# A change to a kernel

A Trainium2 kernel in raw Bass. Each change is traced through the code before it is run; then its result is given, and at the end why.

## The inputs

From the reference program:

~~~python
kernel_name = 'mk_perceiver_d4_seqx_r4_7a2e2a'
~~~

The reference program's inputs, by name, type and shape:

~~~text
x: float32 [8, 64, 256]
ctx_1024: float32 [8, 1601, 256]
mask_BxS2_if1: int32 [8, 1601]
L0_xattn_gamma_media: float32 [256]
L0_xattn_beta_media: float32 [256]
L0_xattn_gamma_lat: float32 [256]
L0_xattn_beta_lat: float32 [256]
L0_xattn_Wq: float32 [256, 1024]
L0_xattn_bq: float32 [1024]
L0_xattn_Wkv: float32 [256, 2048]
L0_xattn_bkv: float32 [2048]
L0_xattn_Wo: float32 [1024, 256]
L0_xattn_bo: float32 [256]
L0_attn_ln1_w: float32 [4, 256]
L0_attn_ln1_b: float32 [4, 256]
L0_attn_attn_w: float32 [4, 256, 768]
L0_attn_attn_b: float32 [4, 768]
L0_attn_aproj_w: float32 [4, 256, 256]
L0_attn_aproj_b: float32 [4, 256]
L0_attn_ln2_w: float32 [4, 256]
L0_attn_ln2_b: float32 [4, 256]
L0_attn_fc_w: float32 [4, 256, 1024]
L0_attn_fc_b: float32 [4, 1024]
L0_attn_mproj_w: float32 [4, 1024, 256]
L0_attn_mproj_b: float32 [4, 256]
L0_ffn_gate_w: float32 [256, 8]
L0_ffn_gate_b: float32 [8]
L0_ffn_sw1: float32 [1, 256, 512]
L0_ffn_sb1: float32 [1, 512]
L0_ffn_sw2: float32 [1, 256, 256]
L0_ffn_sb2: float32 [1, 256]
L0_ffn_rw1: float32 [8, 256, 512]
L0_ffn_rb1: float32 [8, 512]
L0_ffn_rw2: float32 [8, 256, 256]
L0_ffn_rb2: float32 [8, 256]
L1_xattn_Wq: float32 [256, 256]
L1_xattn_Wk: float32 [256, 256]
L1_xattn_Wv: float32 [256, 256]
L1_xattn_Wo: float32 [256, 256]
L1_attn_Wq: float32 [256, 256]
L1_attn_Wk: float32 [256, 64]
L1_attn_Wv: float32 [256, 64]
L1_attn_Wo: float32 [256, 256]
L1_ffn_router_kernel_DE: float32 [256, 8]
L1_ffn_kernel_gating_EDF: float32 [8, 256, 512]
L1_ffn_kernel_up_EDF: float32 [8, 256, 512]
L1_ffn_kernel_down_EFD: float32 [8, 512, 256]
L2_xattn_Wq: float32 [256, 256]
L2_xattn_Wo: float32 [256, 256]
L2_attn_Wq: float32 [256, 256]
L2_attn_Wk: float32 [256, 256]
L2_attn_Wv: float32 [256, 256]
L2_attn_Wff: float32 [256, 256]
L2_attn_bff: float32 [256]
L2_ffn_switch_w: float32 [256, 8]
L2_ffn_switch_b: float32 [8]
L2_ffn_w1: float32 [8, 256, 1024]
L2_ffn_b1: float32 [8, 1024]
L2_ffn_w2: float32 [8, 1024, 256]
L2_ffn_b2: float32 [8, 256]
L3_xattn_Wq: float32 [256, 256]
L3_xattn_bq: float32 [256]
L3_xattn_Wk: float32 [256, 256]
L3_xattn_bk: float32 [256]
L3_xattn_Wv: float32 [256, 256]
L3_xattn_bv: float32 [256]
L3_xattn_Wo: float32 [256, 256]
L3_xattn_bo: float32 [256]
L3_attn_Wd: float32 [2, 256, 64]
L3_attn_bd: float32 [2, 64]
L3_attn_Wi: float32 [2, 256, 64]
L3_attn_bi: float32 [2, 64]
L3_attn_A_log: float32 [2, 64]
L3_attn_Wo: float32 [2, 64, 256]
L3_attn_bo: float32 [2, 256]
L3_attn_Ws: float32 [2, 64, 256]
L3_attn_bs: float32 [2, 256]
L3_attn_gamma: float32 [256]
L3_attn_beta: float32 [256]
L3_ffn_rw: float32 [8, 256]
L3_ffn_rb: float32 [8]
L3_ffn_w1: float32 [8, 256, 1024]
L3_ffn_b1: float32 [8, 1024]
L3_ffn_w2: float32 [8, 1024, 256]
L3_ffn_b2: float32 [8, 256]
L3_ffn_sw1: float32 [256, 1024]
L3_ffn_sb1: float32 [1024]
L3_ffn_sw2: float32 [1024, 256]
L3_ffn_sb2: float32 [256]
~~~

## The kernel

This version passes the check below. Parts that the changes do not touch are left out, as marked.

~~~python
from contextlib import ExitStack
import numpy as np
import concourse.bass as bass
from concourse import mybir
F32 = mybir.dt.float32
F32R = mybir.dt.float32r
I32 = mybir.dt.int32
ALU = mybir.AluOpType
ACT = mybir.ActivationFunctionType
AX = mybir.AxisListType
ds = bass.ds
P = 128
B, S, D = 8, 64, 256
N = B * S
T = N // P
K2 = D // P
# ... lines 17 to 25 left out
LAYERS = 4
# ... lines 27 to 39 left out
ROWS = dict(bo0=D, aproj_b=LAYERS * D, mproj_b=LAYERS * D, gate_b=E, switch_b=E, router_b=E, bff2=D, bo3=D)
# ... lines 41 to 46 left out
def program(nc, A, out):
    with ExitStack() as ctx:
        def sb(name, shape, dt=F32):
            return ctx.enter_context(nc.sbuf_tensor(name, shape, dt))
        def sem(name):
            return ctx.enter_context(nc.semaphore(name))
# ... lines 53 to 59 left out
        hT = sb("hT", [P, K2, N])
# ... lines 61 to 74 left out
        w1 = [sb(f"w1_{i}", [P, K2, 1024]) for i in range(2)]
        w2 = [sb(f"w2_{i}", [P, 8, D]) for i in range(2)]
# ... lines 77 to 115 left out
        THREE = (("hi", "hi"), ("hi", "lo"), ("lo", "hi"))
# ... lines 117 to 120 left out
        stage_done = sem("stage_done")
        inputs_loaded = sem("inputs_loaded")
        stored = sem("stored")
        ones_ready = sem("ones_ready")
        ln_var, ln_std, ln_norm, ln_turned, ln_kept = (sem(n) for n in ("ln_var", "ln_std", "ln_norm", "ln_turned",
                                                                        "ln_kept"))
        wp_loaded = [sem("wp_loaded0"), sem("wp_loaded1")]
        ffn_w = [sem("ffn_w0"), sem("ffn_w1")]
        hid_psum, silu_ready, hid_ready = sem("hid_psum"), sem("silu_ready"), sem("hid_ready")
        y_psum, y_used = sem("y_psum"), sem("y_used")
        x0_loaded = sem("x_weights_loaded")
        bulk_loaded = [sem(f"bulk_loaded{i}") for i in range(6)]
        latent_keys_loaded = sem("latent_keys_loaded")
        lw_loaded = sem("layer_weights_loaded")
        def ln_dve(dve, s, n, src, dst, scale=None, bias=None):
# ... lines 136 to 146 left out
            for t in range(T):
                dve.tensor_scalar(dst[:, t, :], src[:, t, :], ln_mv[:, t, 0:1], ln_rs[:, t:t + 1],
                                  ALU.subtract, ALU.mult).then_inc(ln_norm, 1)
            for half in range(2):
                w = slice(half * 2 * P, (half + 1) * 2 * P)
                dve.wait_ge(ln_turned, 2 * n + half + 1)
                if scale is None:
                    ins = dve.tensor_copy(hT[:, 1, w], ps[:, 2 * half + 1, 0:2 * P])
                else:
                    ins = dve.tensor_scalar(hT[:, 1, w], ps[:, 2 * half + 1, 0:2 * P], scale(1), bias(1),
                                            ALU.mult, ALU.add)
            ins.then_inc(ln_kept, 1)
        def ln_act(act, s, n, scale=None, bias=None, then=ACT.Exp):
# ... lines 160 to 165 left out
            for half in range(2):
                w = slice(half * 2 * P, (half + 1) * 2 * P)
                act.wait_ge(ln_turned, 2 * n + half + 1)
                if scale is None:
                    act.activation(hT[:, 0, w], ps[:, 2 * half, 0:2 * P], ACT.Copy)
                else:
                    act.activation(hT[:, 0, w], ps[:, 2 * half, 0:2 * P], ACT.Identity, bias=bias(0), scale=scale(0))
# ... lines 173 to 175 left out
            pe.wait_ge(stage_done, s)
            for t in range(T):
                pe.wait_ge(ln_norm, 4 * n + t + 1)
                for k in range(K2):
                    ins = pe.transpose(ps[:, 2 * (t // 2) + k, (t % 2) * P:(t % 2 + 1) * P],
                                       src[:, t, k * P:(k + 1) * P], ident)
                if t % 2:
                    ins.then_inc(ln_turned, 1)
        def own(v):
            return v.bitcast(F32)
# ... lines 186 to 193 stand in the diff
        ffn_w2 = {"lo": w_rounded[:, 2 * W1N:3 * W1N].rearrange("p (k n) -> p k n", k=8),
                  "hi": w_rounded[:, 3 * W1N:4 * W1N].rearrange("p (k n) -> p k n", k=8)}
# ... lines 196 to 233 stand in the diff
                    for n, (i, h_) in enumerate(terms):
                        ins = pe.matmul(bank(4 + t, D), ffn_h[h_][:, m, t * P:(t + 1) * P], ffn_w2[i][:, m, :],
                                        start=False, stop=(m == nh - 1 and n == 2))
# ... lines 237 to 258 stand in the diff
                dve.tensor_tensor(acc[:, t, :], bank(4 + t, D), acc[:, t, :], ALU.add).then_inc(y_used, 1)
            dve.drain()
        MSEM = [sem("moe_" + n) for n in ("logits_psum", "shifted", "exp", "cw_ready", "cwT_psum", "cwT_ready",
                                          "base_psum", "w1_split", "w2_split", "x_high", "x_split", "w1_high",
                                          "w2_high")]
        class Moe:
            def __init__(self, name, experts, nh, func, glu, router, rbias, rule, b1, b2, m0, c0, h0, g0, loads0):
                self.m0 = m0
                self.name, self.experts, self.nh, self.func, self.glu = name, experts, nh, func, glu
                self.router, self.rbias, self.rule, self.b1, self.b2 = router, rbias, rule, b1, b2
                self.c0, self.h0, self.g0, self.loads0 = c0, h0, g0, loads0
                (self.logits_ready, self.shifted, self.expd, self.cw_ready, self.cwT_psum, self.cwT_ready,
                 self.base_psum, self.w1_split, self.w2_split, self.x_high, self.x_split, self.w1_high,
# ... lines 272 to 283 left out
                self.hT = {"hi": hT_hi, "lo": hT_lo}
                self.w1 = ({"hi": a_hi, "lo": a_lo}, {"hi": b_hi, "lo": b_lo})
                self.w2 = ({"hi": c_hi, "lo": c_lo}, {"hi": d_hi, "lo": d_lo})
                self.hid = {"hi": hid_hi, "lo": hid_lo}
# ... lines 288 to 295 left out
            def first_layer(self, e, part):
                return self.w1[e % 2][part][:, :, 0:self.width]
            def second_layer(self, e, part):
                return self.w2[e % 2][part][:, 0:self.nh, :]
            def sp(self, sp, sources):
                sp.wait_ge(y_psum, 4 * self.c0)
                for e in range(self.experts):
# ... lines 303 to 305 left out
                    ffn_load(sp, e % 2, *sources(e, e % 2))
# ... lines 307 to 319 left out
            def pe(self, pe, s):
                pe.wait_ge(stage_done, s)
                for t in range(T):
# ... lines 323 to 325 left out
                    for k in range(K2):
                        ins = pe.matmul(o, hT[:, k, t * P:(t + 1) * P], routers[:, self.router, k, :],
# ... lines 328 to 330 left out
                for e in range(self.experts):
                    c, h, g, loads = self.counts(e)
                    nh, w, w2 = self.nh, self.w1[e % 2], self.w2[e % 2]
                    depth = 2 if self.glu else 4
                    pe.wait_ge(self.w1_split, self.m0 + e + 1)
                    for j in range(nh):
                        pe.wait_ge(hid_ready, h + (j - depth + 1))
                        for bk, m in ((2 * (j % 2), j), (2 * (j % 2) + 1, nh + j)) if self.glu else ((j % 4, j),):
                            for n, (ii, jj) in enumerate(THREE):
                                for k in range(K2):
                                    ins = pe.matmul(bank(bk), w[ii][:, k, m * P:(m + 1) * P], self.hT[jj][:, k, :],
                                                    start=(n == 0 and k == 0), stop=(n == 2 and k == K2 - 1))
                        ins.then_inc(hid_psum, 1)
# ... lines 344 to 349 left out
                    for m in range(nh):
                        pe.wait_ge(hid_ready, h + (m + 1))
                        for t in range(T):
                            if m == 0:
                                pe.wait_ge(y_used, 4 * c - 4 + t + 1)
                            for n, (ii, jj) in enumerate(THREE):
                                ins = pe.matmul(bank(4 + t, D), self.hid[ii][:, m, t * P:(t + 1) * P],
                                                w2[jj][:, m, :], start=(m == 0 and n == 0),
                                                stop=(m == nh - 1 and n == 2))
                            if m == nh - 1:
                                ins.then_inc(y_psum, 1)
            def act_weights(self, act, e):
                c, h, g, loads = self.counts(e)
                act.wait_ge(ffn_w[e % 2], 48 * loads)
                act.activation(self.first_layer(e, "hi"), w1[e % 2][:, :, 0:self.width], ACT.Copy)\
                    .then_inc(self.w1_high, 1)
                act.activation(self.second_layer(e, "hi"), w2[e % 2][:, 0:self.nh, :], ACT.Copy)\
                    .then_inc(self.w2_high, 1)
            def dve_weights(self, dve, e):
                dve.wait_ge(self.w1_high, self.m0 + e + 1)
                dve.tensor_tensor(self.first_layer(e, "lo"), w1[e % 2][:, :, 0:self.width],
                                  own(self.first_layer(e, "hi")), ALU.subtract).then_inc(self.w1_split, 1)
                dve.wait_ge(self.w2_high, self.m0 + e + 1)
                dve.tensor_tensor(self.second_layer(e, "lo"), w2[e % 2][:, 0:self.nh, :],
                                  own(self.second_layer(e, "hi")), ALU.subtract).then_inc(self.w2_split, 1)
            def act(self, act, s):
                act.wait_ge(stage_done, s)
                act.activation(self.hT["hi"], hT[:, :, :], ACT.Copy).then_inc(self.x_high, 1)
# ... lines 378 to 383 left out
                for e in range(self.experts):
                    c, h, g, loads = self.counts(e)
                    for j in range(self.nh):
                        bias = dict(bias=self.b1_col(e, j)) if self.b1 else {}
                        act.wait_ge(hid_ready, h + (j - 1))
                        act.wait_ge(hid_psum, h + (j + 1))
# ... lines 390 to 415 left out
            def dve(self, dve, s):
                bc = lambda v: v.unsqueeze(2).to_broadcast([P, T, E])
                dve.wait_ge(stage_done, s)
                dve.wait_ge(self.x_high, self.o + 1)
                dve.tensor_tensor(self.hT["lo"], hT[:, :, :], own(self.hT["hi"]), ALU.subtract)\
# ... lines 421 to 426 left out
                dve.tensor_tensor(self.lg, logits, bc(self.mx), ALU.subtract).then_inc(self.shifted, 1)
# ... lines 428 to 449 left out
                if self.rule == "renormalised":
                    dve.tensor_tensor(self.m2, self.m2, self.mx, ALU.subtract)
# ... lines 452 to 465 left out
                for e in range(self.experts):
                    c, h, g, loads = self.counts(e)
                    for j in range(self.nh):
                        high, low = self.hid["hi"][:, j, :], self.hid["lo"][:, j, :]
# ... lines 470 to 483 left out
                        dve.tensor_tensor(low, full, own(high), ALU.subtract).then_inc(hid_ready, 1)
# ... lines 485 to 488 left out
                    for t in range(T):
                        dve.wait_ge(y_psum, 4 * c + t + 1)
# ... lines 491 to 495 left out
        LNAMES = ("q_psum", "q_ready", "k_psum", "k_ready", "v_psum", "v_ready", "scores_psum", "shifted", "exp",
                  "recip", "normed", "pT_psum", "pT_ready", "o_psum", "oT_ready", "y_psum", "v_zeroed", "row_ready",
                  "row_psum", "mask_ready")
        LSEM = {n: sem("local_" + n) for n in LNAMES}
        class Local:
# ... lines 501 to 548 left out
            def pe(self, pe, s):
# ... lines 550 to 555 left out
                for g in range(K2):
                    for k in range(K2):
                        ins = pe.matmul(bank(g), W[:, 0, k, g * P:(g + 1) * P], hT[:, k, :], start=(k == 0),
# ... lines 559 to 596 left out
            def act_turned(self, act, p):
                act.wait_ge(self.pT_psum, 8 * self.order + p + 1)
                act.activation(self.pT[:, p, :], bank(self.at(p)), ACT.Copy).then_inc(self.pT_ready, 1)
            def act(self, act, s):
                o = self.order
                act.wait_ge(stage_done, s)
                for g in range(K2):
                    act.wait_ge(self.q_psum, 2 * o + g + 1)
                    for hh in range(2):
                        ins = act.activation(self.qbd[:, g, :, hh, :], bank(g).rearrange("p (b q) -> p b q", b=B),
                                             ACT.Copy, scale=const(self.scale)[:, hh:hh + 1])
                    ins.then_inc(self.q_ready, 1)
                act.wait_ge(self.v_zeroed, o + 1)
                for i in range(4):
                    if i % 2 == 0:
                        act.wait_ge(self.v_psum, 2 * o + i // 2 + 1)
                    act.activation(self.v[:, i, :].rearrange("p (a c d) -> p a c d", a=8, d=HD)[:, :, 0:4:3, :],
                                   ps[:, 4 + i // 2, (i % 2) * D:(i % 2 + 1) * D]
                                   .rearrange("p (a c d) -> p a c d", a=8, d=HD), ACT.Copy).then_inc(self.v_ready, 1)
# ... lines 616 to 622 left out
                for g in range(K2):
                    act.wait_ge(self.o_psum, 2 * o + g + 1)
                    for par in range(2):
                        act.activation(self.oT[:, g, :].rearrange("p (i a q) -> p i a q", a=2, q=S)[:, :, par, :],
                                       bank(self.out(g, par), D).rearrange("p (i q) -> p i q", q=S), ACT.Copy)\
# ... lines 628 to 641 left out
            def dve(self, dve, s):
# ... lines 643 to 658 left out
                for p in range(8):
# ... lines 660 to 664 left out
                    dve.tensor_tensor(self.sm[:, p, :].rearrange("p (b k) -> p b k", b=B), scores,
                                      self.mx[:, p, :].unsqueeze(2).to_broadcast([P, B, S]), ALU.subtract)\
# ... lines 667 to 674 left out
        UNIT = [sem("unit_" + n) for n in ("scores_psum", "max_ready", "exp_done", "pT_psum", "pT_by_act",
# ... lines 676 to 678 left out
        class Cross:
# ... lines 680 to 685 left out
            def __init__(self, order, slot, loads, biased, shared):
                self.order, self.slot, self.loads, self.biased, self.shared = order, slot, loads, biased, shared
                self.nj = H // 2
                names = ("weights_split", "q_psum", "q_split", "q_blocks", "ctx_loaded", "x_high", "x_low", "k_psum",
                         "k_high", "k_low", "v_psum", "v_kept", "pv_psum", "pv_copied", "rows_psum", "rows_taken", "oT_final",
                         "y_psum", "v_ones", "k_kept")
                if not XSEM:
                    XSEM.update({n: sem("cross_" + n) for n in names})
# ... lines 694 to 708 left out
                self.xT = {"hi": xhi, "lo": xlo}
                self.q = {"hi": qhi, "lo": qlo}
                self.w = {"hi": whi, "lo": wlo}
# ... lines 712 to 901 left out
                pool.tensor_copy(self.xT["hi"][:, :, a:a + w], self.ctx[:, :, a:a + w]).then_inc(self.x_hi, 1)
            def pool_x_low(self, pool, c):
                pool.drain()
                a, w = self.span(c, "k")
                pool.tensor_tensor(self.xT["lo"][:, :, a:a + w], self.ctx[:, :, a:a + w],
                                   own(self.xT["hi"])[:, :, a:a + w], ALU.subtract).then_inc(self.x_lo, 1)
# ... lines 908 to 936 left out
            def pool(self, pool, s):
# ... lines 938 to 940 left out
                pool.tensor_copy(self.w["hi"], kv)
                pool.drain()
                pool.tensor_tensor(self.w["lo"], kv, own(self.w["hi"]), ALU.subtract).then_inc(self.w_ready, 1)
# ... lines 944 to 970 left out
            def act_k(self, act, b, m, c, at):
# ... lines 972 to 981 left out
                else:
                    act.activation(o, i, ACT.Copy).then_inc(self.k_kept, 1)
# ... lines 984 to 1015 left out
            def act_turn(self, act, J):
                for c in (0, 1):
                    act.wait_ge(self.pT_psum, 4 * J + c + 1)
                    o, i = self.turned(J, c)
                    act.activation(o, i, ACT.Copy).then_inc(self.pT_act, 1)
# ... lines 1021 to 1025 left out
            def act_rows(self, act, b):
                act.wait_ge(self.pv_psum, self.U(b) + 1)
                act.activation(self.acc, bank(6), ACT.Copy).then_inc(self.pv_copied, 1)
# ... lines 1029 to 1053 left out
            def dve_x(self, dve, b, c):
                a, w = self.span(c, "k")
                dve.wait_ge(self.x_hi, 4 * self.U(b) + c + 1)
                dve.tensor_tensor(self.xT["lo"][:, :, a:a + w], self.ctx[:, :, a:a + w],
                                  own(self.xT["hi"])[:, :, a:a + w], ALU.subtract).then_inc(self.x_lo, 1)
            def dve_k(self, dve, c):
# ... lines 1060 to 1062 left out
                for half in range(2):
                    rows_, other = slice(64 * half, 64 * half + 64), slice(64 - 64 * half, 128 - 64 * half)
                    ins = dve.tensor_tensor(self.stacks[other, half, a:a + w], self.kept[n % 2][rows_, 0:w],
                                            own(self.stacks)[rows_, half, a:a + w], ALU.subtract)
# ... lines 1067 to 1086 left out
            def dve(self, dve, s):
# ... lines 1088 to 1090 left out
                for quad in range(4):
# ... lines 1092 to 1098 left out
                    dve.tensor_copy(self.q["hi"][:, quad, :], qf)
                    dve.drain()
                    dve.tensor_tensor(self.q["lo"][:, quad, :], qf, own(self.q["hi"])[:, quad, :], ALU.subtract)\
# ... lines 1102 to 1129 left out
        class First:
# ... lines 1131 to 1137 left out
            def __init__(self):
                self.nj = H0 // 2
                names = ("q_psum", "q_kept", "qp_psum", "qp_copied", "q_split", "var", "std", "norm", "gained",
                         "x_psum", "x_high", "x_low", "rows_psum", "rows_kept", "latents", "affine",
                         "o_psum", "o_taken", "u_psum", "u_kept", "heads_psum", "heads_by_act", "heads_by_dve",
                         "y_psum", "pads")
                (self.q_psum, self.q_kept, self.qp_psum, self.qp_copied, self.q_split, self.var, self.std, self.norm,
                 self.gained, self.x_psum, self.x_hi, self.x_lo, self.rows_psum, self.rows_kept, self.latents,
                 self.affine, self.o_psum, self.o_taken, self.u_psum, self.u_kept, self.oh_psum, self.oh_act, self.oh_dve,
                 self.y_ps, self.pads) = (sem("x0_" + n) for n in names)
# ... lines 1148 to 1154 left out
                self.xT = ({"hi": xs[0], "lo": xs[1]}, {"hi": xs[2], "lo": xs[3]})
# ... lines 1156 to 1169 left out
                self.q = ({"hi": part(0), "lo": part(1)}, {"hi": part(2), "lo": part(3)})
                self.rows = x0
                self.o = hn
            def sp(self, sp, ctx_rows):
                sp.dma_start(self.wq, A["Wq0"].rearrange("(k p) n -> p k n", p=P)).then_inc(x0_loaded, 16)
                self.sp_ctx(sp, ctx_rows, 0)
                sp.dma_start(self.g_row, A["g_media_row"].to_broadcast([P, D])).then_inc(self.affine, 16)
                sp.dma_start(self.wkT, A["Wk0T"].rearrange("(h p) n -> p h n", p=P)).then_inc(x0_loaded, 16)
# ... lines 1178 to 1186 left out
                sp.dma_start(self.wv, A["Wv0"].rearrange("(k p) n -> p k n", p=P)).then_inc(x0_loaded, 16)
                sp.dma_start(self.wo, A["Wo0"].rearrange("(h p) n -> p h n", p=P)).then_inc(x0_loaded, 16)
# ... lines 1189 to 1199 left out
            def pool_pads(self, pool, i):
                for part in ("hi", "lo"):
                    pool.memset(own(self.xT[i][part])[:, :, self.WIDE - 1], 0.0)
                pool.drain().then_inc(self.pads, 1)
            def pool(self, pool):
                self.pool_pads(pool, 0)
                pool.wait_ge(self.affine, 16)
                for b in range(B):
# ... lines 1208 to 1221 left out
                    high, low = (self.q[b % 2][i].rearrange("p k (h q) -> p (k h) q", q=S) for i in ("hi", "lo"))
                    pool.tensor_copy(high, src)
                    pool.drain()
                    pool.tensor_tensor(low, src, own(high), ALU.subtract).then_inc(self.q_split, 1)
# ... lines 1226 to 1280 left out
            def pe(self, pe, s):
                pe.wait_ge(stage_done, s)
                pe.wait_ge(x0_loaded, 32)
                for h in range(H0 + 1):
                    if h < H0:
                        if h >= 2:
                            pe.wait_ge(self.q_kept, h - 1)
                        for k in range(K2):
                            ins = pe.matmul(bank(h % 2), self.wq[:, k, h * P:(h + 1) * P], hT[:, k, :],
# ... lines 1290 to 1304 left out
                for t in range(T):
                    for k in range(K2):
                        ins = pe.transpose(ps[:, t // 2, (t % 2) * D + k * P:(t % 2) * D + (k + 1) * P],
                                           hT[:, k, t * P:(t + 1) * P], ident)
# ... lines 1309 to 1353 left out
            def act_x(self, act, b, i, at):
# ... lines 1355 to 1357 left out
                act.activation(self.xT[b % 2]["hi"][:, f, a:a + w], bank(at, w), ACT.Copy).then_inc(self.x_hi, 1)
            def act_turn(self, act, J, c):
                tiles = self.TURNS[c]
                act.wait_ge(self.pT_psum, 4 * J + c + 1)
                act.activation(self.pT[:, tiles[0]:tiles[-1] + 1, :],
                               bank(4, len(tiles) * P).rearrange("p (a b) -> p a b", b=P), ACT.Copy)\
# ... lines 1364 to 1378 left out
            def act(self, act, s):
                act.wait_ge(stage_done, s)
                self.act_std(act, 0)
                for h in range(H0):
                    for f in range(K2):
                        act.wait_ge(self.qp_psum, K2 * h + f + 1)
                        act.activation(self.qp[:, f, h, :], bank(2 + 2 * ((h + 1) % 2) + f), ACT.Copy)\
# ... lines 1386 to 1390 left out
                act.activation(self.rows[:, :, :].rearrange("p t d -> p (t d)"),
                               ps[:, 0:2, :].rearrange("p a b -> p (a b)"), ACT.Copy).then_inc(self.rows_kept, 1)
# ... lines 1393 to 1433 left out
            def dve_norm(self, dve, b, g):
# ... lines 1435 to 1439 left out
                for kt in self.GROUPS[g]:
                    n = self.TILES[kt]
                    ins = dve.tensor_scalar(m[0:n, kt, :], m[0:n, kt, :], ln_mv[0:n, kt, 0:1], ln_rs[0:n, kt:kt + 1],
                                            ALU.subtract, ALU.mult)
                ins.then_inc(self.norm, 1)
            def dve_x(self, dve, b, i, at):
# ... lines 1446 to 1448 left out
                dve.tensor_tensor(self.xT[b % 2]["lo"][:, f, a:a + w], bank(at, w),
                                  own(self.xT[b % 2]["hi"])[:, f, a:a + w], ALU.subtract).then_inc(self.x_lo, 1)
            def dve_latents(self, dve, b):
                keys = slice(KEYS, KEYS + S)
                high, low = (self.xT[b % 2][i][:, :, keys] for i in ("hi", "lo"))
                dve.tensor_copy(high, hT[:, :, b * S:(b + 1) * S])
                dve.drain()
                dve.tensor_tensor(low, hT[:, :, b * S:(b + 1) * S], own(high), ALU.subtract)
# ... lines 1457 to 1491 left out
            def dve(self, dve, s):
# ... lines 1493 to 1504 left out
                for k in range(K2):
                    dve.tensor_scalar(hT[:, k, :], hT[:, k, :], col("b_media", k), None, ALU.subtract)
# ... lines 1507 to 1560 left out
        class Quat:
# ... lines 1562 to 1565 left out
            def __init__(self):
                (self.pw_psum, self.pw_ready, self.qkv_psum, self.qkv_ready, self.diff_psum, self.diff_ready,
                 self.turns, self.reduced, self.cos_ready, self.product, self.summed, self.c_ready, self.cT_psum,
                 self.cT_act, self.cT_dve, self.z_psum, self.z_ready, self.y_ps) = (
                    sem(f"quat_{n}") for n in ("pw_psum", "pw_ready", "qkv_psum", "qkv_ready", "diff_psum",
                                               "diff_ready", "turns", "reduced", "cos_ready", "product", "summed",
                                               "c_ready", "cT_psum", "cT_by_act", "cT_by_dve", "z_psum", "z_ready",
                                               "y_psum"))
# ... lines 1574 to 1577 left out
                          *[(T, D)] * 9, (K2, N), (K2, N), ends=ends)
                self.buffers, self.c, self.cT, self.zT = more[0:5], more[5:9], more[9], more[10]
            def component(self, part, i, h=None):
                tiles = slice(0, T) if h is None else slice(2 * h, 2 * h + 2)
                a = part * self.W + (0 if i == 2 else HD)
                return (self.x0_, self.x1_, self.x0_, self.x3_)[i][:, tiles, a:a + D]
            def sp(self, sp, s0):
                sp.wait_ge(stage_done, s0)
                for l in range(LAYERS):
                    sp.wait_ge(stage_done, 4 * l + (s0 - 2))
# ... lines 1588 to 1597 stand in the diff
                basis = const("basis").rearrange("p (k n) -> p k n", k=K2)
                for m in range(K2):
                    for k in range(K2):
                        ins = pe.matmul(ps[:, 7, m * D:(m + 1) * D], basis[:, k, m * P:(m + 1) * P], self.pw[:, k, :],
                                        start=(k == 0), stop=(k == K2 - 1))
                ins.then_inc(self.pw_psum, 1)
            def halves(self, w):
                return (0, CHUNK), (1, w - CHUNK)
            def pe_project(self, pe, l, t):
                if t >= 2:
                    pe.wait_ge(self.qkv_ready, 4 * l + t - 1)
                for i, w in self.halves(self.W3):
                    for k in range(K2):
                        ins = pe.matmul(bank(2 * (t % 2) + i, w), hT[:, k, t * P:(t + 1) * P],
# ... lines 1612 to 1683 left out
            def act_diff(self, act, l, t):
                act.wait_ge(self.diff_psum, 4 * l + t + 1)
                a = 4 + 2 * (t % 2)
                act.activation(self.x1_[:, t, :], ps[:, a:a + 2, :].rearrange("p a b -> p (a b)")[:, 0:self.W3],
                               ACT.Copy).then_inc(self.diff_ready, 1)
# ... lines 1689 to 1702 left out
            def act(self, act, s, l):
                act.wait_ge(stage_done, s)
                act.wait_ge(self.pw_psum, l + 1)
                act.activation(self.pw2.rearrange("p k n -> p (k n)"), bank(7), ACT.Copy).then_inc(self.pw_ready, 1)
# ... lines 1707 to 1717 left out
                act.activation(self.cT[:, 0, :], bank(0), ACT.Copy).then_inc(self.cT_act, 1)
# ... lines 1719 to 1741 left out
            def dve_take(self, dve, i, h=None):
                tiles = slice(0, T) if h is None else slice(2 * h, 2 * h + 2)
                c = self.c[0][:, tiles, :]
                ins = dve.tensor_tensor(c, c, self.c[i][:, tiles, :], ALU.subtract)
                if h is not None:
                    ins.then_inc(self.c_ready, 1)
            def dve(self, dve, s, l):
# ... lines 1749 to 1781 left out
                dve.tensor_tensor(b[4], b[4], b[1], ALU.subtract).then_inc(self.product, 1)
# ... lines 1783 to 1820 left out
        spare = sb("spare", [P, 2 * (3 + 2 * LAYERS + 10)])
        class Capped:
# ... lines 1823 to 1827 left out
            def __init__(self):
                names = ("route_psum", "shifted", "exp", "routed", "assignment", "rest_hid_psum", "rest_hid",
                         "rest_psum", "rest_taken", "turned_psum", "first_psum", "kept_by_act", "kept_by_dve",
                         "pre_psum", "biased", "hidden", "y_psum", "y_kept", "out_psum")
                (self.route_psum, self.shifted, self.expd, self.routed, self.assignment, self.f_psum, self.f_hid,
                 self.f_y, self.f_taken, self.t_psum, self.l1_psum, self.kept_act, self.kept_dve, self.pre_psum,
                 self.biased, self.hidden, self.y_ps, self.y_kept, self.out_psum) = (sem("capped_" + n) for n in names)
                self.loaded = bulk_loaded
                ends = []
                (self.lg, self.pr, self.eq, self.oh1, self.oh2, self.mx, self.m2, self.sm, self.t1, self.rest,
                 self.placeT, self.cwT, self.o1, self.o2, self.t2, self.t3, self.t4, self.t5, self.G, self.GT,
                 self.xs, self.hid, self.hb, self.hT, self.ys) = carve(
# ... lines 1840 to 1844 left out
                self.sets = [(w1[0][:, :, :], w2[0][:, :, :]), (w1[1][:, :, :], w2[1][:, :, :]),
# ... lines 1846 to 1851 left out
            def sp(self, sp, s, first, second):
                for i, e in enumerate(self.LOADS):
# ... lines 1854 to 1860 left out
                    sp.dma_start(a, A[first][e, :, :].rearrange("(k p) n -> p k n", p=P)).then_inc(loaded, 16)
                    sp.dma_start(b, A[second][e, :, :].rearrange("(k p) n -> p k n", p=P)).then_inc(loaded, 16)
# ... lines 1863 to 1866 left out
            def pe_rest_first(self, pe, js):
                w = self.pe_wait(pe, E)[0]
                for j in js:
                    if j >= 4:
                        pe.wait_ge(self.f_hid, j - 3)
                    for k in range(K2):
                        ins = pe.matmul(bank(j % 4), w[:, k, j * P:(j + 1) * P], hT[:, k, :], start=(k == 0),
# ... lines 1874 to 1910 left out
            def pe_second(self, pe, p):
# ... lines 1912 to 1915 left out
                for m in range(8):
                    if m % 4 == 0:
                        pe.wait_ge(self.hidden, 2 * p + m // 4 + 1)
                    for i in range(2):
                        ins = pe.matmul(ps[64 * i:64 * i + 64, 3, 0:D],
                                        self.hT[:, p % 2, m, i * CAP:(i + 1) * CAP], ws[i][:, m, :], start=(m == 0),
# ... lines 1922 to 1930 left out
            def pe(self, pe, s):
                pe.wait_ge(stage_done, s)
                for t in range(T):
                    o = ps[:, 4, t * E:(t + 1) * E]
                    pe.matmul(o, one_row, row("router_b"), start=True, stop=False)
                    for k in range(K2):
                        ins = pe.matmul(o, hT[:, k, t * P:(t + 1) * P], routers[:, 3, k, :], start=False,
# ... lines 1938 to 2000 left out
            def act(self, act, s):
# ... lines 2002 to 2009 left out
                act.activation(self.xs[:, 0, :], bank(6), ACT.Copy).then_inc(self.kept_act, 1)
                for p in range(E // 2):
                    act.wait_ge(self.t_psum, p + 1)
                    act.activation(self.GT[:, p, :], bank(4 + p % 2), ACT.Copy).then_inc(self.kept_act, 1)
                for p in range(E // 2):
                    act.wait_ge(self.l1_psum, 2 * p + 1)
                    act.activation(self.pre[:, 0:CHUNK], bank(0), ACT.Copy).then_inc(self.kept_act, 1)
                    if p >= 2:
                        act.wait_ge(self.y_ps, p - 1)
                    for h in range(2):
                        act.wait_ge(self.biased, 2 * p + h + 1)
                        act.activation(self.hT[:, p % 2, 4 * h:4 * h + 4, :], self.hb[:, p % 2, 4 * h:4 * h + 4, :],
# ... lines 2022 to 2033 left out
            def dve_route(self, dve):
# ... lines 2035 to 2039 left out
                dve.tensor_tensor(self.lg, logits, bc(self.mx), ALU.subtract).then_inc(self.shifted, 1)
# ... lines 2041 to 2132 left out
        class Scan:
            NS = 64
            def __init__(self):
                self.loaded, self.in_psum, self.by_act, self.by_dve = (
                    sem(f"scan_{n}") for n in ("loaded", "in_psum", "by_act", "by_dve"))
# ... lines 2138 to 2143 left out
            def sp(self, sp, s):
                sp.wait_ge(stage_done, s)
                for l in range(2):
                    for i, name in enumerate(("Wd", "Wi")):
                        a = (2 * l + i) * K2
                        sp.dma_start(self.win[:, a:a + K2, :], A[name][l, :, :].rearrange("(k p) n -> p k n", p=P))\
                            .then_inc(self.loaded, 16)
                    for i, name in enumerate(("Wos", "Wss")):
                        sp.dma_start(self.wout[0:self.NS, 2 * l + i, :], A[name][l, :, :]).then_inc(self.loaded, 16)
                sp.dma_start(self.small[0:self.NS, :], A["scan_small"]).then_inc(self.loaded, 16)
            def pe(self, pe, s):
# ... lines 2155 to 2157 left out
                for l in range(2):
                    src = hT if l == 0 else self.hid
# ... lines 2160 to 2249 left out
        self1 = Local(1, 1, 1, HD ** -0.5, hT)
        cross2 = Cross(0, 0, 2, False, True)
        self2 = Local(2, 1, 2, D ** -0.5, hT, bo="bff2")
        cross3 = Cross(1, 0, 3, True, False)
        scan = Scan()
        (LN_A, LN_B, FIRST, LN_C, QUAT) = range(5)
        QUAT_END = QUAT + 4 * LAYERS
        (LN_D, MOE0, LN_E, CROSS1, LN_F, SELF1, LN_G, MOE1, LN_H, CROSS2, LN_I, SELF2, LN_J, MOE2, LN_K, CROSS3,
         LN_L, SCAN, LN_M, MOE3, END) = range(QUAT_END + 1, QUAT_END + 22)
        NL = 3 + 2 * LAYERS
# ... lines 2260 to 2264 left out
        def _(sp):
            sp.dma_start(x[:, :, :], A["x"].rearrange("(t p) d -> p t d", p=P)).then_inc(inputs_loaded, 16)
            sp.dma_start(cols[:, :], A["cols"]).then_inc(inputs_loaded, 16)
            sp.dma_start(consts[:, :], A["consts"]).then_inc(inputs_loaded, 16)
            sp.dma_start(rows[:, :], A["rows"]).then_inc(inputs_loaded, 16)
            sp.dma_start(b2_l0[:, :], A["b2_l0"]).then_inc(inputs_loaded, 16)
            sp.dma_start(b2_l2[:, :], A["b2_l2"]).then_inc(inputs_loaded, 16)
            sp.dma_start(b2_l3[:, :], A["b2_l3"]).then_inc(inputs_loaded, 16)
            sp.dma_start(routers[:, :, :, :], A["routers"].rearrange("r (k p) e -> p r k e", p=P))\
                .then_inc(inputs_loaded, 16)
            def attention_weights(slot, names):
                for i, name in enumerate(names):
                    dst = wp[slot][:, i, :, :]
                    sp.dma_start(dst, A[name].rearrange("(k p) n -> p k n", p=P)).then_inc(wp_loaded[slot], 16)
            first.sp(sp, A["ctx"])
# ... lines 2280 to 2282 left out
            quat.sp(sp, QUAT)
            def shared_then_routed(e, par):
                w = A["w1_l0"][e, :, :].rearrange("(k p) n -> p k n", p=P)
                return ((w1[par][:, 0, 0:512], w[:, 0, :]), (w1[par][:, 1, 0:512], w[:, 1, :]),
                        (w2[par][:, 0:2, :], A["w2_l0"][e, :, :].rearrange("(k p) n -> p k n", p=P)))
            def gate_up_down(e, par):
                return ((w1[par][:, :, 0:512], A["gate_l1"][e, :, :].rearrange("(k p) n -> p k n", p=P)),
                        (w1[par][:, :, 512:1024], A["up_l1"][e, :, :].rearrange("(k p) n -> p k n", p=P)),
                        (w2[par][:, 0:4, :], A["down_l1"][e, :, :].rearrange("(k p) n -> p k n", p=P)))
            def wide(a, b):
                def sources(e, par):
                    w = A[a][e, :, :].rearrange("(k p) n -> p k n", p=P)
                    return ((w1[par][:, 0, :], w[:, 0, :]), (w1[par][:, 1, :], w[:, 1, :]),
                            (w2[par][:, :, :], A[b][e, :, :].rearrange("(k p) n -> p k n", p=P)))
# ... lines 2297 to 2299 left out
            sp.dma_start(cross1.keyraw[0:1, :].bitcast(I32), A["mask64"]).then_inc(latent_keys_loaded, 16)
            sp.wait_ge(latent_keys_loaded, 16)
            sp.dma_start(cross1.src64, A["ctx64T"].rearrange("(k p) n -> p k n", p=P)).then_inc(latent_keys_loaded, 16)
# ... lines 2303 to 2307 left out
            cross2.sp(sp, CROSS2, A["ctxT"])
# ... lines 2309 to 2311 left out
            cross3.sp(sp, CROSS3, A["ctxT"])
            scan.sp(sp, CROSS3 + 1)
            moe3.sp(sp, CROSS3 + 1, "w1_l3", "w2_l3")
            sp.wait_ge(stage_done, END)
            sp.dma_start(out.rearrange("(t p) d -> p t d", p=P), x[:, :, :]).then_inc(stored, 16)
            sp.wait_ge(stored, 16)
        @block.gpsimd
        def _(pool):
            pool.memset(ones[:, :], 1.0)
            pool.memset(half_pi[:, :], float(np.pi / 2))
            pool.memset(turn_bias[:, 0:1], ROUND)
            pool.memset(turn_bias[:, 1:2], -ROUND)
            pool.memset(ln_mv[:, :, :], 0.0)
# ... lines 2325 to 2331 stand in the diff
            self2.pool(pool, SELF2)
            cross3.pool(pool, CROSS3)
        @block.tensor
        def _(pe):
            pe.drain().then_inc(y_psum, 4)
            pe.wait_ge(inputs_loaded, 128)
            pe.wait_ge(ones_ready, 1)
            ln = lambda s, n: ln_pe(pe, s, n, hn)
            ln(LN_A, 0)
            ln(LN_B, 1)
            first.pe(pe, FIRST)
            ln(LN_C, 2)
            for l in range(LAYERS):
                quat.pe_weights(pe, 4 * l + QUAT, l)
                ln(4 * l + QUAT, 2 * l + 3)
                quat.pe(pe, 4 * l + (QUAT + 1), l)
                ln(4 * l + (QUAT + 2), 2 * l + 4)
                pe.wait_ge(stage_done, 4 * l + (QUAT + 3))
# ... lines 2350 to 2354 left out
        def _(act):
# ... lines 2356 to 2361 left out
            for l in range(LAYERS):
                ln_act(act, 4 * l + QUAT, 2 * l + 3, lambda k: dcol("ln1_w", l * 2 + k),
                       lambda k: dcol("ln1_b", l * 2 + k), then=ACT.Sin)
                quat.act(act, 4 * l + (QUAT + 1), l)
                ln_act(act, 4 * l + (QUAT + 2), 2 * l + 4, lambda k: dcol("ln2_w", l * 2 + k),
                       lambda k: dcol("ln2_b", l * 2 + k), then=ACT.Gelu)
                act.wait_ge(stage_done, 4 * l + (QUAT + 3))
# ... lines 2369 to 2373 left out
        def _(dve):
# ... lines 2375 to 2381 left out
            dve.wait_ge(stage_done, QUAT)
            dve.tensor_copy(x0[:, :, :], hn[:, :, :])
            dve.drain()
            for l in range(LAYERS):
                ln_dve(dve, 4 * l + QUAT, 2 * l + 3, x0, hn, lambda k: dcol("ln1_w", l * 2 + k),
                       lambda k: dcol("ln1_b", l * 2 + k))
                quat.dve(dve, 4 * l + (QUAT + 1), l)
                ln_dve(dve, 4 * l + (QUAT + 2), 2 * l + 4, x0, hn, lambda k: dcol("ln2_w", l * 2 + k),
                       lambda k: dcol("ln2_b", l * 2 + k))
                dve.wait_ge(stage_done, 4 * l + (QUAT + 3))
# ... lines 2392 to 2432 left out
def kernel(**inputs):
    import concourse.bacc as bacc
    from concourse.bass_utils import run_bass_kernel_spmd as run
    I = {k: np.asarray(v) for k, v in inputs.items()}
# ... lines 2437 to 2457 left out
    arrays = {
# ... lines 2459 to 2471 left out
        "fc_w": I["L0_attn_fc_w"], "mproj_w": I["L0_attn_mproj_w"],
# ... lines 2473 to 2488 left out
    feed, A = {}, {}
    for name, a in arrays.items():
        a = np.ascontiguousarray(a)
        feed["in_" + name] = a
        A[name] = nc.dram_tensor("in_" + name, a.shape, mybir.dt.from_np(a.dtype), kind="ExternalInput").ap()
    out = nc.dram_tensor("out", (N, D), F32, kind="ExternalOutput").ap()
    program(nc, A, out)
    got = run(nc, [feed], core_ids=[0])
    return got.results[0]["out"].reshape(B, S, D)
~~~

## The check

Each version is built for the chip and then run in the instruction-level simulator with its race detector on. The run must end, and the outputs must be finite and agree with the reference within bounds. A version can fail by a data race, a semaphore race, a deadlock, NaN or inf, wrong values, a read of memory that it has not written, or a refusal by the build. The simulator fills memory that was never written with NaN and refuses most reads of bytes that still belong to an earlier tile.

## Change 1, to the kernel above

~~~diff
--- before.py
+++ after.py
@@ -186,8 +186,8 @@
         def ffn_load(sp, par, first, second, third):
             for dst, src in (first, second, third):
                 sp.dma_start(dst, src).then_inc(ffn_w[par], 16)
-        ffn_split, ffn_x_hi, ffn_x_lo, ffn_hid = (sem("ffn_" + n) for n in ("weights_split", "x_high", "x_low",
-                                                                           "hidden_split"))
+        ffn_w1_parts, ffn_w2_lo, ffn_x_parts, ffn_hid = (sem("ffn_" + n) for n in ("w1_parts", "w2_low", "x_parts",
+                                                                                   "hidden_split"))
         W1N = K2 * 1024
         ffn_w1 = {"lo": w_rounded[:, 0:W1N].rearrange("p (k n) -> p k n", k=K2),
                   "hi": w_rounded[:, W1N:2 * W1N].rearrange("p (k n) -> p k n", k=K2)}
@@ -196,38 +196,44 @@
         hid_hi, hid_lo, fx_hi, fx_lo = carve((8, N), (8, N), (K2, N), (K2, N), memory=rounded)
         ffn_h, ffn_x = {"hi": hid_hi, "lo": hid_lo}, {"hi": fx_hi, "lo": fx_lo}
         ffn_raw = hn[:, :, :].rearrange("p t d -> p (t d)").rearrange("p (a n) -> p a n", a=2)
-        def ffn_pool(pool, l):
-            if l:
-                pool.wait_ge(y_psum, 4 * l + 4)
+        def ffn_pool(pool, l, s):
+            pool.wait_ge(ffn_w[0], 48 * l + 32)
+            for k in range(K2):
+                ins = pool.tensor_copy(ffn_w1["hi"][:, k, :], w1[0][:, k, :])
+            ins.then_inc(ffn_w1_parts, 1)
+            if l == 0:
+                pool.drain()
+                for k in range(K2):
+                    ins = pool.tensor_tensor(ffn_w1["lo"][:, k, :], w1[0][:, k, :], own(ffn_w1["hi"])[:, k, :],
+                                             ALU.subtract)
+                ins.then_inc(ffn_w1_parts, 1)
             pool.wait_ge(ffn_w[0], 48 * l + 48)
-            for k in range(K2):
-                pool.tensor_copy(ffn_w1["hi"][:, k, :], w1[0][:, k, :])
             for a in (0, 4):
                 pool.tensor_copy(ffn_w2["hi"][:, a:a + 4, :], w2[0][:, a:a + 4, :])
             pool.drain()
-            for k in range(K2):
-                pool.tensor_tensor(ffn_w1["lo"][:, k, :], w1[0][:, k, :], own(ffn_w1["hi"])[:, k, :], ALU.subtract)
+            pool.wait_ge(stage_done, s)
             for a in (0, 4):
                 ins = pool.tensor_tensor(ffn_w2["lo"][:, a:a + 4, :], w2[0][:, a:a + 4, :],
                                          own(ffn_w2["hi"])[:, a:a + 4, :], ALU.subtract)
-            ins.then_inc(ffn_split, 1)
+            ins.then_inc(ffn_w2_lo, 1)
         def ffn_pe(pe, l, c, h0, b2row):
             nh = 8
             terms = (("hi", "hi"), ("lo", "hi"), ("hi", "lo"))
-            pe.wait_ge(ffn_split, l + 1)
-            pe.wait_ge(ffn_x_hi, 2 * l + 2)
+            pe.wait_ge(ffn_w1_parts, 2 * l + 2)
+            pe.wait_ge(ffn_x_parts, 3 * l + 2)
             for j in range(nh):
                 if j >= 4:
                     pe.wait_ge(hid_ready, h0 + j - 3)
                 for n, (i, x_) in enumerate(terms):
                     if j == 0 and n == 2:
-                        pe.wait_ge(ffn_x_lo, l + 1)
+                        pe.wait_ge(ffn_x_parts, 3 * l + 3)
                     for k in range(K2):
                         ins = pe.matmul(bank(j % 4), ffn_w1[i][:, k, j * P:(j + 1) * P], ffn_x[x_][:, k, :],
                                         start=(n == 0 and k == 0), stop=(n == 2 and k == K2 - 1))
                 ins.then_inc(hid_psum, 1)
             for t in range(T):
                 pe.matmul(bank(4 + t, D), one_row, b2row, start=True, stop=False)
+            pe.wait_ge(ffn_w2_lo, l + 1)
             for m in range(nh):
                 pe.wait_ge(ffn_hid, 8 * l + m + 1)
                 for t in range(T):
@@ -237,22 +243,28 @@
                     if m == nh - 1:
                         ins.then_inc(y_psum, 1)
         def ffn_act(act, l, h0, func, bias):
-            act.activation(ffn_x["hi"][:, 0, :], hT[:, 0, :], ACT.Copy).then_inc(ffn_x_hi, 1)
+            act.activation(ffn_x["hi"][:, 0, :], hT[:, 0, :], ACT.Copy).then_inc(ffn_x_parts, 1)
             for j in range(8):
                 act.wait_ge(hid_psum, h0 + j + 1)
                 if j >= 2:
                     act.wait_ge(ffn_hid, 8 * l + j - 1)
                 act.activation(ffn_raw[:, j % 2, :], bank(j % 4), func, bias=bias(j)).then_inc(hid_ready, 1)
         def ffn_dve_split(dve, l, h0):
-            dve.tensor_copy(ffn_x["hi"][:, 1, :], hT[:, 1, :]).then_inc(ffn_x_hi, 1)
-            dve.wait_ge(ffn_x_hi, 2 * l + 2)
-            dve.tensor_tensor(ffn_x["lo"], hT[:, :, :], own(ffn_x["hi"]), ALU.subtract).then_inc(ffn_x_lo, 1)
+            dve.tensor_copy(ffn_x["hi"][:, 1, :], hT[:, 1, :]).then_inc(ffn_x_parts, 1)
+            dve.wait_ge(ffn_x_parts, 3 * l + 2)
+            dve.tensor_tensor(ffn_x["lo"], hT[:, :, :], own(ffn_x["hi"]), ALU.subtract).then_inc(ffn_x_parts, 1)
             for j in range(8):
                 dve.wait_ge(hid_ready, h0 + j + 1)
                 dve.tensor_copy(ffn_h["hi"][:, j, :], ffn_raw[:, j % 2, :])
                 dve.drain()
                 dve.tensor_tensor(ffn_h["lo"][:, j, :], ffn_raw[:, j % 2, :], own(ffn_h["hi"])[:, j, :], ALU.subtract)\
                     .then_inc(ffn_hid, 1)
+            if l + 1 < LAYERS:
+                dve.wait_ge(ffn_w1_parts, 2 * l + 3)
+                for k in range(K2):
+                    ins = dve.tensor_tensor(ffn_w1["lo"][:, k, :], w1[0][:, k, :], own(ffn_w1["hi"])[:, k, :],
+                                            ALU.subtract)
+                ins.then_inc(ffn_w1_parts, 1)
         def ffn_dve(dve, c, acc):
             for t in range(T):
                 dve.wait_ge(y_psum, 4 * c + t + 1)
@@ -1588,10 +1600,18 @@
                     sp.dma_start(self.aw, A["attn_w"][l, :, :].rearrange("(k p) n -> p k n", p=P)).then_inc(lw_loaded, 16)
                     sp.dma_start(self.pw, A["aproj_w"][l, :, :].rearrange("(k p) n -> p k n", p=P)).then_inc(lw_loaded, 16)
                     sp.dma_start(self.ab, A["attn_b"][l:l + 1, :].to_broadcast([P, self.W3])).then_inc(lw_loaded, 16)
+                    if l:
+                        sp.wait_ge(hid_psum, 8 * l)
+                        sp.wait_ge(ffn_w2_lo, l)
+                    else:
+                        sp.wait_ge(y_psum, 4)
+                    fc = A["fc_w"][l, :, :].rearrange("(k p) n -> p k n", p=P)
+                    for k in range(K2):
+                        sp.dma_start(w1[0][:, k, :], fc[:, k, :]).then_inc(ffn_w[0], 16)
+                    sp.wait_ge(ffn_w1_parts, 2 * l + 1)
                     sp.wait_ge(y_psum, 4 * l + 4)
-                    fc = A["fc_w"][l, :, :].rearrange("(k p) n -> p k n", p=P)
-                    ffn_load(sp, 0, (w1[0][:, 0, :], fc[:, 0, :]), (w1[0][:, 1, :], fc[:, 1, :]),
-                             (w2[0][:, :, :], A["mproj_w"][l, :, :].rearrange("(k p) n -> p k n", p=P)))
+                    sp.dma_start(w2[0][:, :, :], A["mproj_w"][l, :, :].rearrange("(k p) n -> p k n", p=P))\
+                        .then_inc(ffn_w[0], 16)
             def pe_weights(self, pe, s, l):
                 pe.wait_ge(stage_done, s)
                 pe.wait_ge(lw_loaded, 48 * l + 48)
@@ -2325,7 +2345,7 @@
             pool.drain().then_inc(ones_ready, 1)
             first.pool(pool)
             for l in range(LAYERS):
-                ffn_pool(pool, l)
+                ffn_pool(pool, l, 4 * l + (QUAT + 3))
             cross1.pool(pool, CROSS1)
             self1.pool(pool, SELF1)
             cross2.pool(pool, CROSS2)
~~~

### Trace

1. Hunks in order.
   - Semaphores: `ffn_split, ffn_x_hi, ffn_x_lo, ffn_hid` become `ffn_w1_parts, ffn_w2_lo, ffn_x_parts, ffn_hid`; four before, four after.
   - `ffn_pool`: takes `s`; copies w1 hi at `ffn_w[0]` 48l+32, makes w1 lo only for l=0, copies w2 hi at 48l+48, and makes w2 lo after `stage_done` s.
   - `ffn_pe`: new thresholds on `ffn_w1_parts` and `ffn_x_parts`, and `ffn_w2_lo` before the second layer.
   - `ffn_act`, `ffn_dve_split`: the x parts count on one semaphore; DVE makes w1 lo of layer l+1 after its eight hidden splits.
   - Quat `sp`: w1 DMAs moved ahead of y completion; w2 DMA after `ffn_w1_parts` and `y_psum`.
   - gpsimd block: passes `4 * l + (QUAT + 3)`.

2. Counts on `ffn_w1_parts`. Layer 0: Pool hi gives 1, Pool lo gives 2. Layer 1: Pool hi gives 3; DVE in `ffn_dve_split(0)` waits 2·0+3=3 and gives 4. Layer 2: 5, then DVE waits 5 and gives 6. Layer 3: 7, then 8; at l=3 `if l + 1 < LAYERS` is false. PE waits 2, 4, 6, 8, and SP waits 1, 3, 5, 7. Could Pool's hi for layer 2 arrive before DVE's lo for layer 1, so that a different increment meets a wait? Pool needs `ffn_w[0]` 128, whose DMAs follow `sp.wait_ge(hid_psum, 16)`. The layer 1 matmuls behind that count follow `pe.wait_ge(ffn_w1_parts, 4)`. From layer 1 on the two incrementers are therefore strictly alternated.

3. Counts on `ffn_w[0]`. Can the w2 DMA contribute increments toward 48l+32, as with two DMAs in flight on one semaphore? It is issued only after `sp.wait_ge(ffn_w1_parts, 2 * l + 1)`, and Pool gives that after both w1 DMAs reach 48l+32. At l=0 the values are 32, then 48; at l=1, 80, then 96; at l=3, 176, then 192. The next layer's w1 DMAs need `ffn_w2_lo` l+1, which follows Pool's wait for 48l+48. Partial completions, which the Trainium skill's DMA page warns about, cannot mix here. The total stays at 48 per layer for the later Moe waits.

4. Counts on `ffn_x_parts`. ACT and DVE give 3l+1 and 3l+2 in either order; DVE waits 3l+2, then gives 3l+3. For l=0 PE waits 2 and then 3; for l=3, 11 and then 12. Both increments are needed for 3l+2, because DVE's third follows its own wait. ACT's next increment is behind the following layer's normalisation stages, and those follow the completed FFN. Neither threshold is ambiguous.

5. The early overwrite of raw `w1[0]`. SP for layer 1 writes it during FFN 0. Pool reads it for layer 0 in the hi copy and the lo subtract, and `hid_psum` 8 follows PE's wait for 2, so both are finished. For layer 2, Pool (3) and DVE (4) have read layer 1's data, and `hid_psum` 16 follows PE's wait for 4. The first semaphore base needs `hid_psum` to start at zero with eight per layer: `ffn_pe` gives one per j, nh=8, and the initial drain increments `y_psum` only. The call with `h0` is in omitted lines; the printed First and Quat name lists have their own semaphores.

6. Rounded w1. Does Pool overwrite `ffn_w1["hi"]` while PE streams it? The copy for layer l+1 depends on DMAs behind `hid_psum` 8(l+1), carried by the last j=7 matmul; matmuls complete in program order. DVE's lo write waits on Pool's hi copy, so it has the same ordering. The second layer's matmuls in FFN l read only `ffn_h`, `ffn_w2` and, for the bias, `one_row` and `b2row`; the `ffn_w2` slices start at `2 * W1N`, disjoint from `0:2 * W1N`.

7. Producer to consumer across cores and engines. For l=0, Pool's lo subtract reads hi after `pool.drain()`. For l≥1 DVE reads it after the semaphore on the k=1 copy. Each Q7 core handles its instructions in sequence and completion needs all eight, so k=0 is covered. `ffn_w2["hi"]` is followed by `pool.drain()` before the lo subtraction; the intervening `stage_done` wait does not weaken that. DVE operands are SBUF tensors spanning all 128 partitions, so they share a start quadrant and the operation is legal.

8. w2. Raw `w2[0]` for layer l+1 is loaded after `y_psum` 4l+8 and after `ffn_w2_lo` l+1, so Pool's late subtraction has finished reading the old bytes. The hi copy follows that DMA, hence also PE's last reads. The lo write waits `stage_done` 4l+QUAT+7 and is later still. PE reads lo only after `pe.wait_ge(ffn_w2_lo, l + 1)`. At l=3, `y_psum` 20 implies `ffn_w2_lo` 4, protecting MOE0's load, whose base `c0` is set in omitted lines.

9. Deadlock, run for FFN 0. DVE finishes hidden splits 0–7, then blocks for `ffn_w1_parts` 3. That needs SP's layer 1 w1 DMAs: SP passes `stage_done` 4+QUAT−2=QUAT+2, already reached before FFN stage QUAT+3. It then needs `hid_psum` 8, which needs `hid_ready` up to 4 for bank reuse; ACT's last two raw writes need `ffn_hid` up to 6, all supplied before DVE blocks. It needs `ffn_w2_lo` 1: Pool has `ffn_w[0]` 48, since SP issued w2 after `ffn_w1_parts` 1 and the initial `y_psum` 4, and stage QUAT+3 is reached. The w1 DMAs land, Pool gives 3, and DVE continues.

10. Does that path secretly need DVE's y work? SP's wait for `y_psum` 8 stands after the w1 DMAs, and `y_psum` comes from PE, not from `y_used`. FFN 2 repeats this with `hid_psum` 24, `ffn_w2_lo` 3 and `ffn_w1_parts` 7. FFN 3 has no extra DVE wait. No cycle forms.

11. Aliasing. Could attention scratch share w1 or its rounded regions? The carve arguments of Quat are partly omitted. The earlier code already wrote these regions from the end of FFN l−1 through attention l; the new interval adds only the FFN's second layer, whose printed operands include `ffn_h`, `ffn_raw` (hn), `ffn_w2` and `acc`. `ffn_h` and `ffn_x` are carved from `rounded`, not `w_rounded`. At l=0 writes still follow `stage_done` QUAT.

12. Values. PE keeps the same three products and each lo is raw minus rounded hi, from the same layer's raw bytes: DVE in `ffn_dve_split(l)` reads layer l+1, consumed by `ffn_pe` at l+1. No arithmetic changes.

13. Weighing. No fault follows from the printed lines. The riskiest new access is DVE's write of `ffn_w1["lo"]` for the next layer inside the current FFN; `sp.wait_ge(hid_psum, 8 * l)`, carried through the DMA and Pool's increment to `dve.wait_ge(ffn_w1_parts, 2 * l + 3)`, closes it. Residual risk lies in the omitted call arguments and memory carving. The forecast is a pass.

Verdict before the run: it passes the check (chance of passing: 88 in 100).

### Result

The version passed the check.

## Why change 1 passed

A near version failed with a semaphore race:

~~~text
SemaphoreRace: SP (I-163) increments semaphore 111:ffn_w0 from 48 to 64 and is not ordered after Pool (I-530)'s wait for it >= 48, which can be met by SP (I-157) (incremented it to 48) and also by this update: on hardware the wait may pass after either.
~~~

From that version to this one:

~~~diff
--- before.py
+++ after.py
@@ -1603,4 +1603,5 @@
                     if l:
                         sp.wait_ge(hid_psum, 8 * l)
+                        sp.wait_ge(ffn_w2_lo, l)
                     else:
                         sp.wait_ge(y_psum, 4)
@@ -1608,5 +1609,5 @@
                     for k in range(K2):
                         sp.dma_start(w1[0][:, k, :], fc[:, k, :]).then_inc(ffn_w[0], 16)
-                    sp.wait_ge(ffn_w[0], 48 * l + 32)
+                    sp.wait_ge(ffn_w1_parts, 2 * l + 1)
                     sp.wait_ge(y_psum, 4 * l + 4)
                     sp.dma_start(w2[0][:, :, :], A["mproj_w"][l, :, :].rearrange("(k p) n -> p k n", p=P))\
~~~

The easiest place to break is the single count `ffn_w[0]`. SP moves layer l+1's w1 DMAs into FFN l, while Pool may not yet have passed its wait for 48l+48.

The near version shows this for layer 0. Its message names SP (I-163) raising `ffn_w0` from 48 to 64, not ordered after Pool (I-530)'s wait for 48. Those values fit layer 1's first w1 DMA and `pool.wait_ge(ffn_w[0], 48 * l + 48)` at l=0. `hid_psum` 8 proves only that the first-layer matmuls ran, which need w1 and x but not Pool's w2 work.

The added `sp.wait_ge(ffn_w2_lo, l)` closes it: Pool gives `ffn_w2_lo` 1 after that wait.

The second edited line guards the wait one step earlier. Waiting for 32 on `ffn_w[0]` shows SP that the w1 DMAs landed, not that Pool passed its own wait for 32. `ffn_w1_parts` 2l+1 shows that. The message does not name this pair, and the old line was safe too: it orders the w2 DMA after the increments that Pool's wait counts.

The rule is the message's: an update that could also meet a wait must be ordered after it, or after the increments that the wait counted. The Trainium skill's DMA page gives the chip side: increments of two DMAs in flight on one semaphore can mix.

The trace in hindsight. The forecast was right. Step 3 decided it: it asked whether different DMAs could meet one `ffn_w[0]` wait. It closed both places, with `ffn_w1_parts` 2l+1 before the w2 DMA and `ffn_w2_lo` l+1 before the next w1 DMAs. The values 32, 48, 80, 96, 176 and 192 recount correctly.

Steps 5, 8 and 11 rested partly on left-out lines: the `h0` passed to `ffn_act` and its partners, MOE0's `c0`, and Quat's carve. The pass settles those doubts as far as the check reaches, together with step 10's finding that no cycle forms.

To carry over. When a load is moved earlier on a DMA semaphore shared by several transfers, check that each new DMA is issued after every engine has passed its waits for the lower counts, or after the increments that those waits count. Proof that another engine finished with the buffer does not by itself give that order.
